# A change to a kernel

A Trainium2 kernel in raw Bass. Each change is traced through the code before it is run; then its result is given, and at the end why.

## The inputs

The reference program's inputs, by name, type and shape:

~~~text
x: float32 [16, 56, 128]
ctx_1024: float32 [16, 1500, 128]
mask_Bx1xSxS2_if1: int32 [16, 1, 56, 1500]
g_xattn: float32 [2]
g_ffn: float32 [2]
L0_xattn_Wv: float32 [8, 8]
L0_xattn_Wk: float32 [8, 8]
L0_xattn_Wq: float32 [8, 8]
L0_xattn_Wo: float32 [128, 128]
L0_xattn_bo: float32 [128]
L0_ffn_gate_w: float32 [128, 8]
L0_ffn_sh_gate: float32 [128, 256]
L0_ffn_sh_up: float32 [128, 256]
L0_ffn_sh_down: float32 [256, 128]
L0_ffn_rt_gate: float32 [8, 128, 256]
L0_ffn_rt_up: float32 [8, 128, 256]
L0_ffn_rt_down: float32 [8, 256, 128]
L1_xattn_Wq: float32 [1024, 128]
L1_xattn_bq: float32 [1024]
L1_xattn_Wkv: float32 [2048, 128]
L1_xattn_bkv: float32 [2048]
L1_xattn_Wo: float32 [128, 1024]
L1_xattn_bo: float32 [128]
L1_ffn_w_gate: float32 [512, 128]
L1_ffn_w_up: float32 [512, 128]
L1_ffn_w_down: float32 [128, 512]
~~~

## The kernel

This version passes the check below. Parts that the changes do not touch are left out, as marked.

~~~python
import concourse.bass as bass
from concourse import mybir
from contextlib import ExitStack
import math
import struct
F32 = mybir.dt.float32
F16 = mybir.dt.float16
BF16 = mybir.dt.bfloat16
I32 = mybir.dt.int32
ALU = mybir.AluOpType
ACT = mybir.ActivationFunctionType
AX = mybir.AxisListType
def wait(engine, semaphore, value):
    if not isinstance(value, int) or value > 0:
        engine.wait_ge(semaphore, value)
def flamingo_kernel(nc, x, ctx_in, mask, g_xattn, g_ffn,
                    wv0, wk0, wq0, wo0, bo0, gate_w, sh_gate, sh_up, sh_down, rt_gate, rt_up, rt_down,
                    wq1, bq1, wkv1, bkv1, wo1, bo1, w_gate, w_up, w_down, out):
    B, S, E = x.shape
# ... lines 20 to 23 left out
    KC = 12
    KP = S2 // KC
    ROWS = H * S
    NTOK = B * S
    TT = NTOK // 128
    HALF = NTOK // 2
    G = 4
    HG = H // G
    GC = HG * S
    T0 = 8
    R0 = 2 * S
    HALF_ROWS = ROWS // 2
# ... lines 36 to 39 left out
    T1 = ROWS // 128
# ... lines 41 to 54 left out
    EARLY = (B - 2) * S // 128
    ctx = ExitStack()
    with ctx:
# ... lines 58 to 60 left out
        def sem(name):
            if name not in sems:
                sems[name] = ctx.enter_context(nc.semaphore(name))
            return sems[name]
        ident = sb("ident", [128, 128])
        ident16 = sb("ident16", [128, 128], F16)
# ... lines 67 to 114 left out
        c_in = [sb(f"c_in{p}", [KP, KC, E]) for p in range(2)]
# ... lines 116 to 124 left out
        at = [0]
        def carve(shape, dt=F32):
            size = 1
            for n in shape[1:]:
                size *= n
            words = size if dt in (F32, I32) else (size + 1) // 2
            t = region[0:shape[0], at[0]:at[0] + words]
            at[0] += words
            assert at[0] <= REGION, at[0]
            if dt is not F32:
                t = t.bitcast(dt)
            if len(shape) > 2:
                dims = [f"d{n}" for n in range(len(shape) - 1)]
                t = t.rearrange(f"p ({' '.join(dims)}) -> p {' '.join(dims)}", **dict(zip(dims, shape[1:])))
            return t
        q0_flat = carve([97, B * ROWS + 128 - R0], F16)
        q0 = q0_flat[:, 0:B * ROWS].rearrange("q (b r) -> q b r", b=B)
        c_stack = [carve([97, G, KC, 128], F16) for _ in range(2)]
        hole_at = at[0]
        u0 = carve([128, 2, 2, R0])
        out0_w = carve([128, 4, 128])
        c_sum = [carve([KP, 8, 32]) for _ in range(2)]
        any_row = [carve([KP, S]) for _ in range(2)]
        u_raw = [carve([128, R0]) for _ in range(2)]
        inv_b = carve([128, R0])
        sum_3 = carve([KP, 3, E])
        sum_1 = carve([KP, E])
# ... lines 152 to 158 stand in the diff
        mask_bias = [m[:, 0:S2].rearrange("q (c k) -> q c k", c=KC) for m in mask_flat]
        before_p0 = at[0]
        p0 = carve([KP, KC, HALF_ROWS])
        after_p0 = at[0]
        c_pv = [carve([KP, KC, 8, 32]) for _ in range(2)]
        sum_6 = carve([KP, 6, E])
        spread_w = carve([128, 4, 32])
        at[0] = before_p0
# ... lines 167 to 173 left out
        at[0] = 0
# ... lines 175 to 179 left out
        queries_dead = at[0]
        d_w = carve([128, NE + 1, IC, 128])
        g_split = carve([128, NE + 1, 2, INNER0], F16)
        u_split = carve([128, NE + 1, 2, INNER0], F16)
        scores_dead = at[0]
        d_split = carve([128, NE + 1, 2, IC, 128], F16)
        at[0] = 0
        q1 = carve([128, 2, B, ROWS], F16)
# ... lines 188 to 198 stand in the diff
        u1 = carve([128, 2, ROWS])
        at[0] = before_p1
        a1_w = carve([128, H, 128])
        xs_split = carve([128, 2, NTOK], F16)
        xn_split = carve([128, 2, NTOK], F16)
        x_exp = [carve([128, 2, 512], F16) for _ in range(2)]
        hot_mask = [carve([128, 512], F16) for _ in range(2)]
        silu0 = carve([128, 2, 512])
        act0 = carve([128, 2, 512])
        act_split = [carve([128, 2, 512], F16) for _ in range(3)]
# ... lines 209 to 212 left out
        halves1 = [t.bitcast(F16).rearrange("p (n c k) -> p n c k", n=2, c=KC)
                   for t in (u_flat[:, tern_words:tern_words + KC * 128], wg_sb[:].rearrange("p n j h -> p (n j h)"))]
        w_tern, w_tern_t = (t.bitcast(BF16).rearrange("p (n j h) -> p n j h", n=3, j=JC)
                            for t in (g_flat[:, words:words + words // 2], u_flat[:, 0:words // 2]))
        at[0] = 0
        xq = carve([128, TT, E], BF16)
        xq_t = carve([128, TT, 128], BF16)
        hq = carve([128, 2, INNER1], BF16)
        hq_t = carve([128, 2, JC, 128], BF16)
# ... lines 222 to 227 stand in the diff
        T_BANK = 6
        def score_banks1(par, t):
            first = 3 * ((t + par) % 2)
            return bank[:, first:first + 3, 0:4 * KP]
        def pair(u):
            return bank[:, 3 + 2 * (u % 2):5 + 2 * (u % 2), :]
        def pair_flat(u, dt=F32):
            t = pair(u).rearrange("p a b -> p (a b)")
            return t if dt is F32 else t.bitcast(dt)
        def pair_chunks(u, cols):
# ... lines 238 to 244 left out
        def wait_ring0(pe, b, par, *what):
            k, at_b, at_par = RING0.index(what) - 2, b, par
            while True:
# ... lines 248 to 256 left out
                kind, n = RING0[k][:2]
# ... lines 258 to 263 left out
                elif kind == "prep":
                    pe.wait_ge(sem(f"ct_done0_{n}"), at_b + 2)
# ... lines 266 to 274 left out
        def wait_apart(engine, name, *waits):
            for semaphore, count in waits:
                wait(engine, semaphore, count)
            engine.sem_inc(sem(f"passed_{name}"), 1)
# ... lines 279 to 286 left out
        def per_use(b, par, n):
            if isinstance(b, int):
                return ((b - par) // 2 + 1) * n
            return (b - par) * (n // 2) + n
# ... lines 291 to 301 left out
        assert EARLY == TT - 1
        def in_bank_7(t):
            return bank[:, 7, 128 * (t % 4):128 * (t % 4 + 1)]
        def load(engine, name, pairs):
# ... lines 306 to 335 stand in the diff
            grp = 0 if t < GROUPS1[1][0] else 1
            first = GROUPS1[grp][0]
            if t == first:
                wait_apart(sp, "sp", (sem("pv_done1"), 4 * (b - 1) + 2 * grp + 2))
            wait_apart(sp, "sp", (sem("low_done1"), b * T1 + t + 1))
            sp.dma_start_transpose(p1[grp][:, 1, :, 128 * (t - first):128 * (t - first + 1)],
                                   halves1[(t + par) % 2][:, 1].rearrange("p c k -> p (c k)"))\
                .then_inc(turned1(b, par, t)[0], 16)
        def sync_inverse_out1(sp, b, par, grp):
            a, z = GROUPS1[grp]
            wait_apart(sp, "sp", (sem("inverse_row1"), 2 * b + grp + 1))
            sp.dma_start(inverse_rows[par, 128 * a:128 * z].rearrange("(t p) -> t p", p=128), inverse_row[0:z - a, :])\
                .then_inc(sem("inverse_out1"), 16)
        def sync_inverse_back1(sp, b, par, grp):
            a, z = GROUPS1[grp]
            wait_apart(sp, "sp", (sem("inverse_out1"), (2 * b + grp + 1) * 16))
            wait_apart(sp, "sp", (sem("u_scaled1"), 2 * b + grp))
            sp.dma_start(x_norm_t[:, 128 * a:128 * z],
# ... lines 354 to 362 stand in the diff
            load(sp, "in_x", [(x_tok[:], x.rearrange("b s e -> (b s) e").rearrange("(t p) e -> p t e", p=128))])
# ... lines 364 to 372 stand in the diff
                    load(sp, "in_w1", [(wo1_sb[:], wo1.rearrange("e (k p) -> e k p", p=128)),
                                       (wq1_sb[:], wq1.rearrange("(k p) e -> p k e", p=128))])
                    kv = wkv1.rearrange("(k two part d) e -> two part d k e", two=2, part=2, d=D1)
                    for two in range(2):
# ... lines 377 to 414 stand in the diff
            sync_inverse_out1(sp, B - 1, 1, 1)
            sync_inverse_back1(sp, B - 1, 1, 1)
# ... lines 417 to 426 left out
            pool.tensor_tensor(rstd[:, a:z], rstd[:, a:z], half_neg[:, a:z], ALU.pow).then_inc(sem("ln_rstd"), 1)
        def pool_high1(pool, b, par, t):
# ... lines 429 to 438 stand in the diff
                pool.memset(m[:], 0.0).then_inc(sem("const_0"), 1)
# ... lines 440 to 443 left out
            for m in (ident, ident16, ident_b):
# ... lines 445 to 462 left out
            pool.memset(c_split0[:], 0.0).then_inc(sem("pad0"), 1)
            for e in range(NE):
                pool.memset(expert_id[:, e:e + 1], float(e - NE)).then_inc(sem("const"), 1)
            for p in range(2):
# ... lines 467 to 475 stand in the diff
            def mask0(b, par):
                wait_apart(pool, "pool", (sem("mask_in"), (b + 1) * 32), (sem("max_done0"), (b - 1) * T0),
                           (sem("st0"), (b - 1) * (2 * NP)))
                pool.tensor_scalar(mask_bias[par][:], mask_in[:].rearrange("q (p c) -> q c p", c=KC),
                                   0.0, NEG, ALU.is_equal, ALU.mult).then_inc(sem("mask_done"), 1)
            def context_pv0(b, par):
                wait_apart(pool, "pool", (sem(f"ctx_in0_{par}"), per_use(b, par, 16)), (sem("pv_done0"), 2 * (b - 1)),
                           (sem("pv_const"), 4))
                pool.tensor_copy(c_pv[par][:, :, :, 1:17], c_in[par][:].rearrange("p c (j d) -> p c j d", d=16))\
                    .then_inc(sem("c_pv0"), 1)
            def context_sum0(b, par):
                pool.tensor_tensor(sum_6[:], c_in[par][:, 0:6, :], c_in[par][:, 6:12, :], ALU.add).then_inc(sem("sum_step0"), 1)
# ... lines 488 to 492 left out
                pool.tensor_tensor(c_sum[par][:, :, 1:17], sum_1[:].rearrange("p (j d) -> p j d", d=16),
                                   sum_3[:, 2, :].rearrange("p (j d) -> p j d", d=16), ALU.add).then_inc(sem("c_sum0"), 1)
# ... lines 495 to 524 left out
            def low_weights(third):
                part = slice(3 * third, 3 * third + 3)
                for n, (w, split) in enumerate(((g_w, g_split), (u_w, u_split))):
                    pool.wait_ge(sem("gu_high"), 2 * third + n + 1)
                    pool.tensor_tensor(split[:, part, 1, :], w[:, part, :], split[:, part, 0, :], ALU.subtract)\
                        .then_inc(sem("gu_low"), 1)
# ... lines 531 to 537 stand in the diff
                pool.wait_ge(sem("hot_mask"), r + 1)
# ... lines 539 to 549 left out
            pool_rstd(pool, 3, 2 * TT + 4, (4, TT))
# ... lines 551 to 558 stand in the diff
        def pe_norm_t(pe, layer):
            pe.wait_ge(sem("ln_norm"), TT * (layer + 1))
            wait(pe, sem("const"), 1)
# ... lines 562 to 567 left out
                pe.transpose(where(t), block_t[:, 128 * t:128 * (t + 1)], ident[:]).then_inc(sem("block_turned"), 1)
        def pe_norm_half(pe, tiles):
            pe.wait_ge(sem("ln_norm"), TT * 2 + tiles[-1] + 1)
            for t in tiles:
# ... lines 572 to 578 stand in the diff
                                 c_stack[par][0:96, t // 2, 4 * k:4 * k + 4, 0:KP], start=True, stop=True)
            last.then_inc(sem("scores0"), 1)
        def pe_neg0(pe, b, par, h, place):
            pe.wait_ge(sem("negc0"), b * 2 + (h + 1))
            for t in range(4):
                last = pe.matmul(place[:, 0, R0 * t:R0 * (t + 1)], negc[:, t:t + 1].broadcast_to((R0, 128)), ident16[0:R0, 0:R0],
                                 start=True, stop=True)
            if h == 0:
                last = pe.matmul(place[:, 1, 0:S], none_valid[:].broadcast_to((R0, 128)), ident16[0:R0, 0:S],
                                 start=True, stop=True)
            last.then_inc(sem("neg_turned0"), 1)
        def pe_st0(pe, b, par, h, i):
# ... lines 591 to 594 left out
            for n in range(2):
# ... lines 596 to 599 left out
                for g in range(2):
                    rows = HALF_ROWS * h + GC * g
# ... lines 602 to 604 left out
        def pe_pv0(pe, b, par, h, i):
            if i == 0:
                wait(pe, sem("u_raw0"), b * 2 + h)
                pe.wait_ge(sem("c_sum0"), b + 1)
# ... lines 609 to 630 left out
        def pe_prep0(pe, b, n, place):
            pe.wait_ge(sem("low0"), b + 1)
            if isinstance(b, int) and b == 0 and n == 0:
                pe.wait_ge(sem("const"), 3)
# ... lines 635 to 648 stand in the diff
            return bank[:, T_BANK, :].bitcast(F16)[:, 0:UC * 128]
        def pe_turn1(pe, b, par, t, u, after_proj=False):
            if u == 0:
                pe.wait_ge(sem("high_done1"), b * T1 + t + 1)
            wait(pe, sem("high_copied1"), 2 * (b * T1 + t) + u)
            if after_proj:
                pe.wait_ge(sem("block_done1"), b)
            if isinstance(b, int) and b == B - 1 and t in (3, 4) and u == 0:
                pe.wait_ge(sem("residual"), 2 * TT + (4 if t == 3 else EARLY))
            for c in range(UC):
                last = pe.transpose(turned_half1()[:, 128 * c:128 * (c + 1)], halves1[(t + par) % 2][:, 0, UC * u + c, :],
                                    ident16[:])
# ... lines 661 to 668 left out
            return bank[0:4, T_BANK, 384:512]
# ... lines 670 to 690 stand in the diff
            a, z = GROUPS1[grp]
            cols = 128 * (z - a)
            if first == 0:
                for t in (z - 2, z - 1):
                    pe.wait_ge(*turned1(b, par, t))
# ... lines 696 to 705 stand in the diff
        @block.tensor
        def _(pe):
            pe_norm_t(pe, 0)
            pe.wait_ge(sem("diag"), 3)
            pe.matmul(bank[:, 2, 0:E], block_diag[:, 0, :], block_diag[:, 1, :], start=True, stop=True)\
                .then_inc(sem("w0_made"), 1)
            pe.wait_ge(sem("in_w0"), 32)
            pe.transpose(bank[:, 3, 0:E], wo0_sb[:], ident[:]).then_inc(sem("w0_made"), 1)
            pe.wait_ge(sem("ln_t"), 2)
            pe.wait_ge(sem("w0_place"), G)
            for n in range(2 * H):
# ... lines 717 to 722 left out
                if n == 8:
                    pe.wait_ge(sem("w0_place"), G + 4)
# ... lines 725 to 784 left out
            def heads4(two, k, n, lhs, rhs, name):
                rows = slice(64 * two, 64 * two + 64)
# ... lines 787 to 795 left out
            pe.wait_ge(sem("residual"), TT)
# ... lines 797 to 802 left out
            for t in range(TT):
                last = pe.matmul(bank[:, 2, NE * t:NE * (t + 1)], x_norm_t[:, 128 * t:128 * (t + 1)],
# ... lines 805 to 817 stand in the diff
            def hot_rows(n):
                half, e = n // (NE + 1), n % (NE + 1)
                if e < NE:
                    a, z = FFN_HALVES[half]
                    r = half * NE + e
                    wait(pe, sem("hot_mask"), r)
# ... lines 824 to 844 left out
                last = pe.matmul(bank[:, 7, 2 * k:2 * k + 2], wk1_sb[:, k, :], bq1_pad[:, k, :], start=True, stop=True)
# ... lines 846 to 852 stand in the diff
                half, e = n // (NE + 1), n % (NE + 1)
# ... lines 854 to 863 left out
                wait(pe, sem("act0"), m - 1)
# ... lines 865 to 905 left out
            def layer1(b, par, first, last):
                for t in range(T1):
# ... lines 908 to 912 left out
                    has_turn = not (first and t == 0)
                    proj = t == T1 - 1 and par == 0 and not first
                    if t >= 5:
                        product = (b, par, 0, 3 * (t - 5), 3 * (t - 4))
                    elif t < 2:
                        product = (b - 1, 1 - par, 0, 3 * (t + 2), 3 * (t + 3))
# ... lines 919 to 934 stand in the diff
                    elif has_turn:
                        pe_turn1(pe, *turn, 0)
                    if has_product:
                        pe_pv1(pe, *product[:4], middle)
                    if has_turn:
                        pe_turn1(pe, *turn, 0 if proj else 1, proj)
                    if has_product and middle < product[4]:
                        pe_pv1(pe, *product[:3], middle, product[4])
                    if proj:
                        pe_turn1(pe, *turn, 1)
                    if last and t in (3, 4):
                        pe.wait_ge(sem("high_copied1"), 2 * (b * T1 + t))
# ... lines 947 to 953 left out
            def up1(t):
                wait(pe, sem("act1"), t - 1)
# ... lines 956 to 959 left out
            def down1(t):
# ... lines 961 to 969 left out
                wait(pe, sem("final"), t - 1)
                if t == 1:
                    pe.wait_ge(sem("residual"), 3 * TT)
# ... lines 973 to 992 left out
        def act_norm_t(act, layer):
            for n in range(2):
                act.wait_ge(sem("ln_turned"), TT * layer + (4 if n == 0 else TT))
                cols = 512 if n == 0 else NTOK - 512
                act.copy(x_norm_t[:, 512 * n:512 * n + cols], bank[:, n, 0:cols]).then_inc(sem("ln_t"), 1)
# ... lines 998 to 1001 left out
        def act_u0(act, b, par, h):
# ... lines 1003 to 1006 left out
            act.copy(u_raw[h][:], bank[:, U_BANK, 0:R0]).then_inc(sem("u_raw0"), 1)
# ... lines 1008 to 1015 left out
        def act_exp1(act, b, par, t):
            act.wait_ge(sem("max_done1"), b * T1 + t + 1)
            wait(act, sem("low_done1"), b * T1 + t - 1)
            wait(act, sem("inv_done1"), (b - 1) * T1 + t + 1)
            act.activation(e_row[(t + par) % 2][:].rearrange("p (a k) -> p a k", a=3), score_banks1(par, t), ACT.Exp,
                           bias=neg_shift[:, t:t + 1], accum_out=row_sum[:, t:t + 1]).then_inc(sem("exp_done1"), 1)
        def act_high1(act, b, par, t, u):
            grp = 0 if t < GROUPS1[1][0] else 1
            at = t - GROUPS1[grp][0]
            act.wait_ge(sem("turned_high1"), 2 * (b * T1 + t) + u + 1)
            if at == 0:
                wait(act, sem("pv_done1"), 4 * (b - 1) + 2 * grp + u + 1)
            act.copy(p1[grp][:, 0, UC * u:UC * (u + 1), 128 * at:128 * (at + 1)],
                     turned_half1().rearrange("p (c r) -> p c r", c=UC)).then_inc(sem("high_copied1"), 1)
        def act_inverse1(act, b, grp):
            act.wait_ge(sem("inverse_turned1"), 2 * b + grp + 1)
# ... lines 1032 to 1049 stand in the diff
        def _(act):
            def load_table(function):
# ... lines 1052 to 1072 left out
            act.copy(wo0_t[:], bank[:, 3, 0:E]).then_inc(sem("w0_sb"), 1)
            for n in range(2 * H):
# ... lines 1075 to 1078 left out
                if n == 10:
                    act.wait_ge(sem("w0_made"), 3)
                    act.copy(out0_w[:].rearrange("p a e -> p (a e)"), bank[:, 4, :]).then_inc(sem("w0_sb"), 1)
# ... lines 1082 to 1094 left out
            def gu_high(third):
                part = slice(3 * third, 3 * third + 3)
                for w, split in ((g_w, g_split), (u_w, u_split)):
                    act.copy(split[:, part, 0, :], w[:, part, :]).then_inc(sem("gu_high"), 1)
# ... lines 1099 to 1107 left out
            for n in range(2):
                act.copy(wo1_t[:, 4 * n:4 * n + 4, :].rearrange("p a b -> p (a b)"), bank[:, 3 + n, :]).then_inc(sem("w1_t"), 1)
            def heads_out(dst, two, k, n, name, scale):
                act.activation(dst[:].rearrange("p (k two) e -> p two k e", two=2)[:, two, 4 * k:4 * k + 4, :],
                               bank[:, n, :].rearrange("p (k e) -> p k e", k=4), ACT.Copy, scale=scale).then_inc(sem(name), 1)
# ... lines 1113 to 1119 stand in the diff
                heads_out(out1_w, two, k, n, "heads_sb", 1.0)
            act.wait_ge(sem("top"), 1)
# ... lines 1122 to 1131 left out
            for n in range(2):
                cols = 512 if n == 0 else NTOK - 512
# ... lines 1134 to 1136 left out
            for a, z in FFN_HALVES:
                act.copy(xs_split[:, 0, a:z], bank[:, 5 if a == 0 else 6, 0:z - a]).then_inc(sem("xs_t"), 1)
            def hot_mask_out(n):
                half, e = n // (NE + 1), n % (NE + 1)
                if e < NE:
# ... lines 1142 to 1144 left out
                    wait(act, sem("x_exp"), r - 1)
                    act.copy(hot_mask[r % 2][:, 0:z - a], bank[:, 0, 0:z - a]).then_inc(sem("hot_mask"), 1)
            def act_high(m):
                a, z = FFN_HALVES[m // (UNITS0 // 2)]
                act.wait_ge(sem("act0"), m + 1)
                wait(act, sem("down0"), m - 2)
                act.copy(act_split[m % 3][:, 0, 0:z - a], act0[:, m % 2, 0:z - a]).then_inc(sem("act_high"), 1)
# ... lines 1152 to 1167 left out
            act.copy(xn_split[:, 0, :], x_norm_t[:]).then_inc(sem("xn_t"), 1)
            for m in range(UNITS0):
                a, z = FFN_HALVES[m // (UNITS0 // 2)]
                act.wait_ge(sem("up0"), 2 * m + 1)
                wait(act, sem("act0"), m - 1)
# ... lines 1173 to 1180 left out
                if m in (19, 21):
                    for n in ((0, 1), (2,))[(m - 19) // 2]:
                        act.wait_ge(sem("w_turned"), n + 1)
                        act.copy(w_tern_t[:, n].rearrange("p a b -> p (a b)"), tern_turned(n)).then_inc(sem("w_t"), 1)
# ... lines 1185 to 1195 left out
                if n == 1:
                    block_out(1)
# ... lines 1198 to 1209 stand in the diff
                    if proj:
                        act_block1(act, b)
# ... lines 1212 to 1228 left out
            act.copy(xq_t[:, 0:EARLY].rearrange("p a b -> p (a b)"), bank[:, 4, 0:64 * EARLY].bitcast(BF16)).then_inc(sem("xq_t"), 1)
            def turned_h(t):
                act.wait_ge(sem("hq_turned"), t + 1)
                wait(act, sem("down1"), t - 1)
                if t == LATE_AT:
                    act.copy(xq_t[:, TT - 1, :], bank[:, 4 + t % 2, 256:320].bitcast(BF16)).then_inc(sem("xq_t"), 1)
                act.copy(hq_t[:, t % 2].rearrange("p a b -> p (a b)"), bank[:, 4 + t % 2, 0:256].bitcast(BF16))\
                    .then_inc(sem("hq_t"), 1)
            for t in range(TT):
                act.wait_ge(sem("up1"), 2 * t + 1)
                wait(act, sem("act1"), t - 1)
# ... lines 1240 to 1248 left out
        def dve_stats(dve, layer, tiles):
            for t in tiles:
                if layer == 0:
                    dve.wait_ge(sem("in_x"), 16)
                else:
                    dve.wait_ge(sem("residual"), TT * (layer - 1) + t + 1)
                dve.bn_stats(stats[:, t, :], x_tok[:, t, :]).then_inc(sem("ln_stats"), 1)
            for t in tiles:
                dve.wait_ge(sem("ln_stats"), TT * layer + t + 1)
                dve.bn_aggr(mean_var[:, t, :], stats[:, t, :]).then_inc(sem("ln_var"), 1)
        def dve_norm(dve, number, tiles):
            dve.wait_ge(sem("ln_rstd"), number + 1)
            for t in tiles:
                dve.tensor_scalar(x_norm[:, t, :], x_tok[:, t, :], mean_var[:, t, 0:1], rstd[:, t:t + 1],
                                  ALU.subtract, ALU.mult).then_inc(sem("ln_norm"), 1)
        def dve_residual(dve, turned, gate, tiles, where):
            dve.wait_ge(sem("block_turned"), turned)
            for t in tiles:
                dve.scalar_tensor_tensor(x_tok[:, t, :], where(t), tanh_g[:, gate:gate + 1], x_tok[:, t, :],
                                         ALU.mult, ALU.add).then_inc(sem("residual"), 1)
# ... lines 1269 to 1277 left out
        def dve_neg0(dve, b, par, h, place):
# ... lines 1279 to 1286 left out
            if h == 0:
                wait(dve, sem("pv_done0"), (b - 1) * 2)
                dve.tensor_copy(any_row[par][:], place[0:KP, 1, 0:S]).then_inc(sem("any_row0"), 1)
        def dve_inv0(dve, b, h, place):
            dve.wait_ge(sem("spread0"), b * 2 + (h + 1))
# ... lines 1292 to 1302 stand in the diff
            dve.tensor_reduce(neg_max[:, t:t + 1], score_banks1(par, t), AX.XY, ALU.max, negate=True)\
                .then_inc(sem("raw_max1"), 1)
            dve.wait_ge(sem("raw_max1"), b * T1 + t + 1)
            wait(dve, sem("exp_done1"), (b - 1) * T1 + t + 1)
# ... lines 1307 to 1310 left out
        def dve_scale1(dve, b, par, grp):
            a, z = GROUPS1[grp]
            dve.wait_ge(sem("pv_done1"), b * 4 + 2 * grp + 2)
            dve.wait_ge(sem("inverse1"), (b * 2 + grp + 1) * 16)
            if grp == 0 and par == 0:
                wait(dve, sem("projected1"), b)
            dve.tensor_tensor(u1[:, par, 128 * a:128 * z], bank[:, U_BANK, 0:128 * (z - a)], x_norm_t[:, 128 * a:128 * z],
                              ALU.mult).then_inc(sem("u_scaled1"), 1)
        def dve_low1(dve, b, par, t):
# ... lines 1320 to 1324 left out
            dve.tensor_tensor(half[:, 1, :, 0:KP], e_row[(t + par) % 2][:].rearrange("p (c k) -> p c k", c=KC),
                              half[:, 0, :, 0:KP], ALU.subtract).then_inc(sem("low_done1"), 1)
        @block.vector
        def _(dve):
# ... lines 1329 to 1360 left out
            for p in range(2):
                dve.memset(c_pv[p][:, :, :, 0:1], 1.0).then_inc(sem("pv_const"), 1)
                dve.memset(c_sum[p][:, :, 0:1], float(KC)).then_inc(sem("pv_const"), 1)
            for n in range(2 * H):
                h, half = n // 2, n % 2
                dve.wait_ge(sem("q0_high"), n + 1)
                low = q0[64:96, 8 * half:8 * half + 8, S * h:S * (h + 1)]
# ... lines 1368 to 1374 stand in the diff
            dve_neg0(dve, 0, 0, 0, pair(0))
            dve_max0(dve, 0, 0, 4)
            def layer0(b, par, first, last):
                for h in range(2):
# ... lines 1379 to 1382 left out
                    if not first:
# ... lines 1384 to 1416 left out
            dve.wait_ge(sem("route"), 6)
# ... lines 1418 to 1425 stand in the diff
                    .then_inc(sem("xs_t"), 1)
            for third in range(3):
                part = slice(3 * third, 3 * third + 3)
                dve.wait_ge(sem("d_high"), third + 1)
                dve.scalar_tensor_tensor(d_split[:, part, 1].rearrange("p e c h -> p e (c h)"),
                                         d_w[:, part].rearrange("p e c h -> p e (c h)"), W_SCALE,
                                         d_split[:, part, 0].rearrange("p e c h -> p e (c h)"), ALU.mult, ALU.subtract)\
# ... lines 1433 to 1437 left out
            def act_low(m):
                a, z = FFN_HALVES[m // (UNITS0 // 2)]
                dve.wait_ge(sem("act_high"), m + 1)
                dve.tensor_tensor(act_split[m % 3][:, 1, 0:z - a], act0[:, m % 2, 0:z - a], act_split[m % 3][:, 0, 0:z - a],
                                  ALU.subtract).then_inc(sem("act_low"), 1)
# ... lines 1443 to 1468 left out
            for m in range(UNITS0):
# ... lines 1470 to 1476 left out
                wait(dve, sem("act_low"), m - 1)
# ... lines 1478 to 1487 left out
            for n in range(2 * H):
# ... lines 1489 to 1491 left out
                dve.scalar_tensor_tensor(q1[:, 1][part], bank[:, n % 4, 0:HALF].rearrange("p (b s) -> p b s", s=S),
                                         q_bias[:, h:h + 1], q1[:, 0][part], ALU.add, ALU.subtract).then_inc(sem("q1_low"), 1)
# ... lines 1494 to 1498 left out
            for half in halves1:
                for n in range(2):
                    dve.memset(half[:, n, :, KP:128], 0.0).then_inc(sem("const_set"), 1)
# ... lines 1502 to 1522 left out
            def quantise(call, a, z):
# ... lines 1524 to 1537 left out
                dve.tensor_tensor(x, x, scale.unsqueeze(2).broadcast_to((128, z - a, E)), ALU.mult).then_inc(sem("xq_s"), 1)
# ... lines 1539 to 1551 left out
            for t in range(TT):
# ... lines 1553 to 1576 left out
                wait(dve, sem("hq_turned"), t - 1)
# ... lines 1578 to 1599 left out
~~~

## The check

Each version is built for the chip and then run in the instruction-level simulator with its race detector on. The run must end, and the outputs must be finite and agree with the reference within bounds. A version can fail by a data race, a semaphore race, a deadlock, NaN or inf, wrong values, a read of memory that it has not written, or a refusal by the build. The simulator fills memory that was never written with NaN and refuses most reads of bytes that still belong to an earlier tile. The race detector takes semaphore waits and drains, with what follows from them, as order. Queue order serves between TensorE's matmuls and transposes, except in the row-tile case below; on another engine it does not order a compute instruction's write after an earlier compute instruction's read, whatever the distance. It also counts as data races, when nothing orders them, two engines on one PSUM bank and 32-partition quadrant, reads included; two matmuls from different row tiles of one tiling mode into one bank and quadrant; and two Pool instructions in which different Q7 cores both read or both write the same 16 partitions, the cores being counted from each operand's start partition. A wait on an engine's compute instruction covers its earlier compute instructions. Most reads of SBUF or PSUM bytes last written under another tensor's name are refused, padding included.

## Change 1, to the kernel above

~~~diff
--- before.py
+++ after.py
@@ -152,7 +152,7 @@
         split_at = B * ROWS + H * 128
         assert at[0] <= split_at
         at[0] = split_at
-        c_split0 = carve([128, KC, G, 2, 32], F16)
+        c_split0 = carve([128, KC, 2, G, 32], F16)
         c_t0 = carve([128, 2, KC, 128], F16)
         mask_in = carve([R0, S2], I32)
         mask_flat = [carve([R0, S2 + 4], BF16) for _ in range(2)]
@@ -188,11 +188,11 @@
         out1_w = carve([128, H, 128])
         assert queries_dead <= (B - 3) * ROWS // 2 and scores_dead <= hole_at
         assert at[0] == split_at
-        c_split1 = carve([128, 2, KC, E], F16)
-        c_keep1 = [carve([128, 2, KC, E], F16)[0:KP],
+        c_split1 = carve([128, KC, 2, E], F16)
+        c_keep1 = [carve([128, KC, 2, E], F16)[0:KP],
                    g_w[:].rearrange("p e i -> p (e i)")[0:KP, 0:KC * E].bitcast(F16)
-                   .rearrange("p (n c e) -> p n c e", c=KC, n=2)]
-        c_t1 = [carve([128, 2, KC, 128], F16) for _ in range(2)]
+                   .rearrange("p (c n e) -> p c n e", c=KC, n=2)]
+        c_t1 = [carve([128, KC, 2, 128], F16) for _ in range(2)]
         GROUPS1 = [(0, 4), (4, T1)]
         before_p1 = at[0]
         p1 = [carve([128, 2, KC, 128 * (b - a)], F16) for a, b in GROUPS1]
@@ -222,6 +222,7 @@
         silu1 = carve([128, 2, INNER1])
         act1 = carve([128, 2, INNER1])
         inverse_row = place[0:4].rearrange("p g d -> p (g d)")
+        split_rows = nc.dram_tensor("split_rows", [B, KP, KC, 2, E], F16, kind="Internal").ap()
         inverse_rows = nc.dram_tensor("inverse_rows", [2, ROWS], F32, kind="Internal").ap()
         bank = ctx.enter_context(nc.psum_tensor("bank", [128, 8, 512], F32))
         U_BANK = 7
@@ -306,30 +307,31 @@
             for dst, src in pairs:
                 few = src.shape[-1] * src.shape[0] <= 1024 or len(src.shape) == 2 and src.shape[1] <= 8
                 engine.dma_start(dst, src, allow_slow_non_contiguous=few).then_inc(sem(name), 16)
-        def sync_load_context(sp, layer, b, par):
-            if layer == 0:
-                wait_apart(sp, "sp", (sem("low0"), b - 1))
-                wait_apart(sp, "sp", (sem("c_sum0"), b - 1))
-            else:
-                wait_apart(sp, "sp", (sem("split_done1"), b - 1))
-            sp.dma_start(c_in[par][:], ctx_in[b].rearrange("(p c) e -> p c e", c=KC))\
-                .then_inc(sem(f"ctx_in{layer}_{par}"), 16)
+        def sync_load_context(sp, b, par):
+            wait_apart(sp, "sp", (sem("low0"), b - 1))
+            wait_apart(sp, "sp", (sem("c_sum0"), b - 1))
+            sp.dma_start(c_in[par][:], ctx_in[b].rearrange("(p c) e -> p c e", c=KC)).then_inc(sem(f"ctx_in0_{par}"), 16)
         def sync_load_mask(sp, b):
             wait_apart(sp, "sp", (sem("mask_done"), b))
             for two in range(2):
                 sp.dma_start(mask_in[two * S:(two + 1) * S, :], mask[b, 0]).then_inc(sem("mask_in"), 16)
         def sync_stack(sp, b, par):
             wait_apart(sp, "sp", (sem("st0"), (b - 1) * (2 * NP)))
-            for g in range(G):
-                if g % 2 == 0:
-                    wait_apart(sp, "sp", (sem(f"ct_done0_{g // 2}"), b + 1))
-                rows = 64 * (g % 2)
-                sp.dma_start(c_stack[par][0:64, g], c_t0[rows:rows + 64, g // 2]).then_inc(sem(f"stack{par}_{g}"), 16)
-                sp.dma_start(c_stack[par][64:96, g], c_t0[rows:rows + 32, g // 2]).then_inc(sem(f"stack{par}_{g}"), 16)
+            for n in range(2):
+                wait_apart(sp, "sp", (sem(f"ct_done0_{n}"), b + 1))
+                for g in range(G):
+                    for at in ((0, 64), (32,))[n]:
+                        sp.dma_start(c_stack[par][at:at + 32, g], c_t0[32 * g:32 * g + 32, n])\
+                            .then_inc(sem(f"stack{par}_{g}"), 16)
+        def sync_split_out(sp, b):
+            wait_apart(sp, "sp", (sem("low0"), b + 1))
+            sp.dma_start(split_rows[b], c_split0[0:KP].rearrange("p c n g d -> p c n (g d)")).then_inc(sem("split_out0"), 16)
+        def sync_split_in(sp, b):
+            wait_apart(sp, "sp", (sem("c_turned1"), 16 * b))
+            sp.dma_start(c_split1[0:KP], split_rows[b]).then_inc(sem("split_in1"), 16)
         def sync_keep(sp, b, par):
-            wait_apart(sp, "sp", (sem("split_done1"), b + 1))
             wait_apart(sp, "sp", (sem("pv_done1"), 4 * (b - 1)))
-            sp.dma_start(c_keep1[par], c_split1[0:KP]).then_inc(sem("kept1"), 16)
+            sp.dma_start(c_keep1[par], split_rows[b]).then_inc(sem(f"kept1_{par}"), 16)
         def turned1(b, par, t):
             return sem(f"turned1_{(t + par) % 2}"), 56 * (b - par) + 16 * ((T1 * par + t) // 2 + 1)
         def sync_turn1(sp, b, par, t):
@@ -354,9 +356,9 @@
                          inverse_rows[par, 128 * a:128 * z].unsqueeze(0).broadcast_to((128, 128 * (z - a))))\
                 .then_inc(sem("inverse1"), 16)
         def sync_turn_context1(sp, b, par):
-            wait_apart(sp, "sp", (sem("split_done1"), b + 1))
+            wait_apart(sp, "sp", (sem("split_in1"), 16 * (b + 1)))
             wait_apart(sp, "sp", (sem("scores1"), (b - 1) * T1))
-            sp.dma_start_transpose(c_t1[par].rearrange("p n c k -> p (n c) k"), c_split1.rearrange("p n c e -> p (n c e)"))\
+            sp.dma_start_transpose(c_t1[par].rearrange("p c n k -> p (c n) k"), c_split1.rearrange("p c n e -> p (c n e)"))\
                 .then_inc(sem("c_turned1"), 16)
         @block.sync
         def _(sp):
@@ -364,9 +366,9 @@
             for n, w in enumerate((wq0, wk0, wv0)):
                 sp.dma_start(w8[:, n, :], w.unsqueeze(0).broadcast_to((H, D0, D0))).then_inc(sem("in_w8"), 16)
             load(sp, "in_w0", [(wo0_sb[:], wo0), (bo0_col[:], bo0.rearrange("(e o) -> e o", o=1))])
-            sync_load_context(sp, 0, 0, 0)
+            sync_load_context(sp, 0, 0)
             sync_load_mask(sp, 0)
-            sync_load_context(sp, 0, 1, 1)
+            sync_load_context(sp, 1, 1)
             def layer0(b, par, first, last):
                 if last:
                     sp.wait_ge(sem("st0"), (B - 3) * 2 * NP)
@@ -377,38 +379,42 @@
                         load(sp, "in_w1", [(wk1_sb[64 * two:64 * two + 64], kv[two, 0]),
                                            (wv1_sb[64 * two:64 * two + 64], kv[two, 1])])
                 else:
+                    sync_split_out(sp, b + 1)
                     if not (isinstance(b, int) and b + 2 >= B):
-                        sync_load_context(sp, 0, b + 2, par)
+                        sync_load_context(sp, b + 2, par)
                     sync_stack(sp, b + 1, 1 - par)
                     if not (isinstance(b, int) and b + 2 >= B):
                         sync_load_mask(sp, b + 2)
+            sync_split_out(sp, 0)
             sync_stack(sp, 0, 0)
             sync_load_mask(sp, 1)
             batches(sp, layer0)
-            sp.wait_ge(sem("c_sum0"), B)
-            sync_load_context(sp, 1, 0, 0)
-            sync_load_context(sp, 1, 1, 1)
+            sp.wait_ge(sem("split_out0"), 16 * B)
+            sp.wait_ge(sem("ct_turned0"), 2 * B)
+            sync_split_in(sp, 0)
             sp.wait_ge(sem("st0"), B * 2 * NP)
             load(sp, "in_down0", [
                 (d_w[:, 0:NE].rearrange("p e c h -> p (e c) h"), rt_down.rearrange("e (c p) h -> p (e c) h", p=128)),
                 (d_w[:, NE], sh_down.rearrange("(c p) h -> p c h", p=128))])
+            sync_turn_context1(sp, 0, 0)
+            sync_split_in(sp, 1)
             sp.wait_ge(sem("w_tern"), 3)
             sync_keep(sp, 0, 0)
             def layer1(b, par, first, last):
-                if not (isinstance(b, int) and b + 2 >= B):
-                    sync_load_context(sp, 1, b + 2, par)
+                if not last:
+                    sync_turn_context1(sp, b + 1, 1 - par)
                 for t in range(T1):
                     sync_turn1(sp, b, par, t)
                     if t == 1 and not first:
                         sync_inverse_out1(sp, b - 1, 1 - par, 1)
                     if t == 2 and not first:
                         sync_inverse_back1(sp, b - 1, 1 - par, 1)
+                    if t == 4:
+                        sync_inverse_out1(sp, b, par, 0)
                     if t == 5:
-                        sync_inverse_out1(sp, b, par, 0)
-                    if t == 6:
                         sync_inverse_back1(sp, b, par, 0)
-                    if t == 2 and not last:
-                        sync_turn_context1(sp, b + 1, 1 - par)
+                    if t == 3 and not (isinstance(b, int) and b + 2 >= B):
+                        sync_split_in(sp, b + 2)
                     if t == GROUPS1[1][0] and not last:
                         sync_keep(sp, b + 1, 1 - par)
             batches(sp, layer1)
@@ -429,10 +435,6 @@
             wait_apart(pool, "pool", (sem("exp_done1"), b * T1 + t + 1), (sem("turned_high1"), 2 * (b * T1 + t - 1)))
             pool.tensor_copy(halves1[(t + par) % 2][:, 0, :, 0:KP], e_row[(t + par) % 2][:].rearrange("p (c k) -> p c k", c=KC))\
                 .then_inc(sem("high_done1"), 1)
-        def pool_context1(pool, b, par):
-            pool.wait_ge(sem("high1"), b + 1)
-            pool.tensor_tensor(c_split1[0:KP, 1], c_in[par][:], c_split1[0:KP, 0], ALU.subtract)\
-                .then_inc(sem("split_done1"), 1)
         @block.gpsimd
         def _(pool):
             for m in (bq1_pad, ident, ident16, ident_b, expert_row, spread_w, row_of):
@@ -467,9 +469,10 @@
                 pool.memset(mask_flat[p][:, S2:S2 + 4], 0.0).then_inc(sem("pad0"), 1)
             pool.wait_ge(sem("pad0"), 3)
             def split0(b, par):
-                wait_apart(pool, "pool", (sem(f"ctx_in0_{par}"), per_use(b, par, 16)), (sem("ct_turned0"), 2 * b))
+                wait_apart(pool, "pool", (sem(f"ctx_in0_{par}"), per_use(b, par, 16)), (sem("ct_turned0"), 2 * b),
+                           (sem("split_out0"), 16 * b))
                 source = c_in[par][:].rearrange("p c (g d) -> p c g d", g=G)
-                high, low = c_split0[0:KP, :, :, 0, :], c_split0[0:KP, :, :, 1, :]
+                high, low = c_split0[0:KP, :, 0], c_split0[0:KP, :, 1]
                 pool.tensor_copy(high, source).then_inc(sem("high0"), 1)
                 pool.wait_ge(sem("high0"), b + 1)
                 pool.tensor_tensor(low, source, high, ALU.subtract).then_inc(sem("low0"), 1)
@@ -531,7 +534,6 @@
             low_weights(0)
             low_weights(1)
             pool_rstd(pool, 1, TT, (0, TT))
-            pool_context1(pool, 0, 0)
             low_weights(2)
             def expert_tokens(r):
                 a, z = FFN_HALVES[r // NE]
@@ -551,8 +553,6 @@
             def layer1(b, par, first, last):
                 for t in range(T1):
                     pool_high1(pool, b, par, t)
-                    if t == 2 and not last:
-                        pool_context1(pool, b + 1, 1 - par)
             batches(pool, layer1)
             pool_rstd(pool, 4, 3 * TT, (0, EARLY))
             pool_rstd(pool, 5, 3 * TT + EARLY, (EARLY, TT))
@@ -572,7 +572,7 @@
                 pe.transpose(in_bank_7(t), x_norm[:, t, :], ident[:]).then_inc(sem("ln_turned"), 1)
         def pe_rows0(pe, b, par, t):
             if t % 2 == 0:
-                pe.wait_ge(sem(f"stack{par}_{t // 2}"), per_use(b, par, 32))
+                pe.wait_ge(sem(f"stack{par}_{t // 2}"), per_use(b, par, 48))
             wait(pe, sem("max_done0"), b * T0 + t)
             for k in range(3):
                 last = pe.matmul(bank[:, k, 0:4 * KP], q0_flat[0:96, bass.ds(b * ROWS + R0 * t, 128)],
@@ -635,14 +635,8 @@
             into = place.rearrange("p a b -> p (a b)").bitcast(F16)
             for c in range(KC):
                 last = pe.transpose(into[:, 128 * c:128 * (c + 1)],
-                                    c_split0[:, c, 2 * n:2 * n + 2].rearrange("p g two d -> p (g two d)"), ident16[:])
+                                    c_split0[:, c, n].rearrange("p g d -> p (g d)"), ident16[:])
             last.then_inc(sem("ct_turned0"), 1)
-        def pe_prep(pe):
-            for n in range(2):
-                pe.wait_ge(sem("split_done1" if n else "high1"), 1)
-                for c in range(KC):
-                    last = pe.transpose(pair_flat(n, F16)[:, 128 * c:128 * (c + 1)], c_split1[:, n, c, :], ident16[:])
-                last.then_inc(sem("ct_turned1"), 1)
         def projected1():
             return bank[:, T_BANK, 0:2 * S]
         def turned_half1():
@@ -670,21 +664,17 @@
         def pe_inverse1(pe, b, par, grp):
             a, z = GROUPS1[grp]
             pe.wait_ge(sem("inv_done1"), b * T1 + z)
-            pe.wait_ge(sem("high_copied1"), 2 * (b * T1 + (T1 if grp == 1 else GROUPS1[0][1])))
-            if grp == 0 and isinstance(b, int) and b == B - 1:
-                pe.wait_ge(sem("residual"), 2 * TT + EARLY)
+            pe.wait_ge(sem("high_copied1"), 2 * (b * T1 + (T1 - 1 if grp == 1 and not (isinstance(b, int) and b == B - 1)
+                                                            else T1 if grp == 1 else 3)))
             pe.transpose(inverse_turned()[0:z - a], row_inv[:, par, a:z], ident[:]).then_inc(sem("inverse_turned1"), 1)
         def pe_scores1(pe, b, par, t):
             if t == 0:
-                if isinstance(b, int) and b == 0:
-                    pe.wait_ge(sem("ct_done1"), 2)
-                else:
-                    pe.wait_ge(sem("c_turned1"), b * 16)
+                pe.wait_ge(sem("c_turned1"), 16 * (b + 1))
             wait(pe, sem("exp_done1"), b * T1 + t - 1)
             for k in range(3):
                 for ql, cl in ((0, 0), (0, 1), (1, 0)):
                     last = pe.matmul(score_banks1(par, t)[:, k, :], q1[:, ql, b, 128 * t:128 * (t + 1)],
-                                     c_t1[par][:, cl, 4 * k:4 * k + 4, 0:KP],
+                                     c_t1[par][:, 4 * k:4 * k + 4, cl, 0:KP],
                                      start=(ql == 0 and cl == 0), stop=(ql == 1))
             last.then_inc(sem("scores1"), 1)
         def pe_pv1(pe, b, par, grp, first, end):
@@ -696,10 +686,10 @@
                 pe.wait_ge(sem("high_copied1"), 2 * (b * T1 + z))
                 wait(pe, sem("u_scaled1"), 2 * b + grp)
                 if grp == 0:
-                    pe.wait_ge(sem("kept1"), (b + 1) * 16)
+                    pe.wait_ge(sem(f"kept1_{par}"), per_use(b, par, 16))
             for c in range(first, end):
                 for cl, pl in ((0, 0), (0, 1), (1, 0)):
-                    last = pe.matmul(bank[:, U_BANK, 0:cols], c_keep1[par][:, cl, c, :], p1[grp][0:KP, pl, c, :],
+                    last = pe.matmul(bank[:, U_BANK, 0:cols], c_keep1[par][:, c, cl, :], p1[grp][0:KP, pl, c, :],
                                      start=(c == 0 and cl + pl == 0), stop=(c == KC - 1 and cl == 1))
                 if c in (UC - 1, KC - 1):
                     last.then_inc(sem("pv_done1"), 1)
@@ -805,13 +795,11 @@
                                  gate_w_sb[:], start=True, stop=True)
             last.then_inc(sem("logits"), 1)
             pe.wait_ge(sem("heads_sb"), 8)
-            pe_prep(pe)
             pe.wait_ge(sem("one_hot"), 1)
             for t in range(TT):
                 last = pe.transpose(bank[0:NE, t // 4, 128 * (t % 4):128 * (t % 4 + 1)], one_hot[:, t, :], ident[:])
             last.then_inc(sem("hot_turned"), 1)
             pe.wait_ge(sem("x_scored"), 1)
-            pe.wait_ge(sem("ct_done1"), 1)
             for t in range(TT):
                 last = pe.transpose(in_banks_56(t), x_norm[:, t, :], ident[:])
             last.then_inc(sem("xs_turned"), 1)
@@ -846,7 +834,6 @@
             for k in range(8):
                 last = pe.matmul(bank[:, 7, H:H + 1], wo1_t[:, k, :], bv1_col[:, k:k + 1], start=(k == 0), stop=(k == 7))
             last.then_inc(sem("w1_bias"), 1)
-            pe.wait_ge(sem("ct_done1"), 2)
             pe.wait_ge(sem("xs_t"), 4)
             for m in range(UNITS0):
                 n, ic = m // IC, m % IC
@@ -919,16 +906,16 @@
                     else:
                         product = (b - 1, 1 - par, 1, 4 * (t - 2), 4 * (t - 1))
                     has_product = t >= 5 or not first
-                    middle = product[4] if t == 1 else product[3] + (3 if t == 5 else 2)
-                    if t == 1 and not first:
+                    middle = product[4] if t == 1 else product[3] + (3 if t in (0, 4) else 2)
+                    if t == 0 and not first:
                         pe_inverse1(pe, b - 1, 1 - par, 1)
-                    if t == 5:
+                    if t == 4:
                         pe_inverse1(pe, b, par, 0)
-                    if t in (1, 5) and has_product:
+                    if t in (0, 4) and has_product:
                         pe_pv1(pe, *product[:4], product[3] + 1)
                         product = (*product[:3], product[3] + 1, product[4])
-                    if t in (1, 5) and (t == 5 or not first):
-                        pe.wait_ge(sem("inverse_row1"), 2 * b + t // 5)
+                    if t == 4 or t == 0 and not first:
+                        pe.wait_ge(sem("inverse_row1"), 2 * b + t // 4)
                     if proj:
                         pe.wait_ge(sem("high_copied1"), 2 * (b * T1 + t - 1))
                         pe_proj1(pe, b)
@@ -1032,18 +1019,11 @@
             wait(act, sem("inverse_out1"), (2 * b + grp) * 16)
             a, z = GROUPS1[grp]
             act.copy(inverse_row[0:z - a], inverse_turned()[0:z - a]).then_inc(sem("inverse_row1"), 1)
-        def act_split1(act, b, par):
-            act.wait_ge(sem(f"ctx_in1_{par}"), per_use(b, par, 16))
-            if not (isinstance(b, int) and b == 0):
-                act.wait_ge(sem("ct_turned1"), 2)
-                wait(act, sem("c_turned1"), 16 * (b - 1))
-                act.wait_ge(sem("kept1"), 16 * b)
-            act.copy(c_split1[0:KP, 0], c_in[par][:]).then_inc(sem("high1"), 1)
         def act_context0(act, b, par, n, place):
             act.wait_ge(sem("ct_turned0"), 2 * b + n + 1)
             if not (isinstance(b, int) and b == 0):
-                for g in (2 * n, 2 * n + 1):
-                    act.wait_ge(sem(f"stack{1 - par}_{g}"), per_use(b - 1, 1 - par, 32))
+                for g in range(G):
+                    act.wait_ge(sem(f"stack{1 - par}_{g}"), per_use(b - 1, 1 - par, 48))
             act.copy(c_t0[:, n].rearrange("p c k -> p (c k)"),
                      place.rearrange("p a b -> p (a b)").bitcast(F16)[:, 0:KC * 128]).then_inc(sem(f"ct_done0_{n}"), 1)
         @block.scalar
@@ -1113,7 +1093,6 @@
             for i, (k, two, n) in enumerate(((0, 0, 7), (0, 1, 2), (1, 0, 0), (1, 1, 1))):
                 act.wait_ge(sem("heads_made"), i + 1)
                 heads_out(a1_w, two, k, n, "heads_sb", SCALE1)
-            act_split1(act, 0, 0)
             act_norm_t(act, 1)
             for i, (k, two, n) in enumerate(((0, 0, 3), (0, 1, 4), (1, 0, 5), (1, 1, 6))):
                 act.wait_ge(sem("heads_made"), i + 5)
@@ -1198,12 +1177,10 @@
             load_table(ACT.Exp)
             def layer1(b, par, first, last):
                 for t in range(T1):
-                    if t == 1 and not first:
+                    if t == 0 and not first:
                         act_inverse1(act, b - 1, 1)
-                    if t == 5:
+                    if t == 4:
                         act_inverse1(act, b, 0)
-                    if t == 1 and not last:
-                        act_split1(act, b + 1, 1 - par)
                     turn = (b, par, t - 1) if t > 0 else (b - 1, 1 - par, T1 - 1)
                     has_turn = not (first and t == 0)
                     proj = t == T1 - 1 and par == 0 and not first
@@ -1292,11 +1269,11 @@
             if not (isinstance(b, int) and b == 0 and h == 0):
                 dve.wait_ge(sem("u_done0"), b * 2 + h)
             dve.reciprocal(inv_b[:], place[:, 0, 0:R0]).then_inc(sem("inv0"), 1)
-        def dve_context(dve, layer, halves):
+        def dve_context(dve, halves):
             for n in halves:
-                dve.wait_ge(sem(f"ct_turned{layer}"), n + 1)
-                dve.tensor_copy((c_t0 if layer == 0 else c_t1[0])[:, n].rearrange("p c k -> p (c k)"),
-                                pair_flat(n, F16)[:, 0:KC * 128]).then_inc(sem(f"ct_done0_{n}" if layer == 0 else "ct_done1"), 1)
+                dve.wait_ge(sem("ct_turned0"), n + 1)
+                dve.tensor_copy(c_t0[:, n].rearrange("p c k -> p (c k)"),
+                                pair_flat(n, F16)[:, 0:KC * 128]).then_inc(sem(f"ct_done0_{n}"), 1)
         def dve_max1(dve, b, par, t):
             dve.wait_ge(sem("scores1"), b * T1 + t + 1)
             wait(dve, sem("max_done1"), (b - 1) * T1 + t + 1)
@@ -1368,7 +1345,7 @@
                 dve.tensor_tensor(low, bank[64:96, n % 3, 0:HALF].rearrange("p (b s) -> p b s", s=S), low,
                                   ALU.subtract).then_inc(sem("q0_low"), 1)
                 if n == 20:
-                    dve_context(dve, 0, (0, 1))
+                    dve_context(dve, (0, 1))
             dve.wait_ge(sem("const_set"), 4)
             for t in range(4):
                 dve_max0(dve, 0, 0, t)
@@ -1418,8 +1395,6 @@
             dve.wait_ge(sem("ln_turned"), 2 * TT)
             dve.tensor_tensor(x_norm[:], x_norm[:], score[:].unsqueeze(2).broadcast_to((128, TT, E)), ALU.mult)\
                 .then_inc(sem("x_scored"), 1)
-            dve_context(dve, 1, (1,))
-            dve_context(dve, 1, (0,))
             dve.wait_ge(sem("xs_t"), 2)
             for a, z in FFN_HALVES:
                 dve.tensor_tensor(xs_split[:, 1, a:z], bank[:, 5 if a == 0 else 6, 0:z - a], xs_split[:, 0, a:z], ALU.subtract)\
~~~

### Trace

1. The hunks, in the diff's order.
   - `c_split0` becomes [128, KC, 2, G, 32]. `c_split1`, `c_keep1` and `c_t1` take chunk before half.
   - New DRAM `split_rows` [B, KP, KC, 2, E].
   - SP: layer 1 context loads go. `sync_stack` issues three 32-row DMAs per g. `sync_split_out` and `sync_split_in` are new; `sync_keep` loses its `split_done1` wait and reads `split_rows[b]`; `kept1` becomes `kept1_{par}`.
   - SP layer 1: context turn at the top, `sync_split_in` at t=3, inverse out/back at t=4/5.
   - Pool: `pool_context1` goes; `split0` also waits `split_out0`.
   - PE: `pe_rows0` waits 48; `pe_prep` and the `ct_done1` waits go; `pe_inverse1` moves to t=0/4 with new counts, and its `residual` wait goes.
   - ACT: `act_split1` goes; `act_context0` waits for all stacks; inverse copies move.
   - DVE: `dve_context` serves layer 0 only.

2. Is the stack still high, low, high? Each transpose takes `c_split0[:, c, n]`, 4*32 = 128 columns, so partition 32g+d of `c_t0[:, n]` holds half n. High goes to 0 and 64, low to 32. That is three DMAs, 48 per (par, g). `per_use(b, par, 48)` gives 48 for b=0 or 1, 96 for b=2, and (b-par)*24+48 in a loop. All are full totals.

3. May `c_t0` be overwritten early? `act_context0` waits for every g of batch b-1 at 48, so all twelve DMAs have landed. Every stack g now needs both `ct_done0` values, so PE must issue both preps of a batch before its rows t=0. RING0 and PE's layer 0 order are left out; nothing printed shows the reverse.

4. Do split rows deadlock or mix? `sync_split_out(0)` precedes stack 0. `split0(1)` waits `split_out0` >= 16 and `ct_turned0` >= 2. `layer0(0)` issues out 1 after `low0` >= 2, whose input was loaded in the prologue. In a middle trip, out b+1 needs `split0(b+1)`, which needs out b, issued one trip earlier. The DMAs on `split_out0` are therefore serial. The last batch's out is issued in the next-to-last trip.

5. Who wrote `c_split1` before its transpose reads 128 partitions? Rows 0:KP come from `sync_split_in`. The rest keeps `pool.memset(c_split0[:], 0.0)`: both carves start at `split_at`, hold KC*256 F16 elements and belong to `region`, so the name agrees. Before the first in, SP waits `split_out0` >= 16*B and `ct_turned0` >= 2*B, so the DMA reads, PE reads and Pool writes are over.

6. Is the first write of `c_t1[0]` too early? The input shapes give S=56, H=16, ROWS=896, T1=7. From `split_at`, `c_t1[0]` covers words 3072 to 4608, formerly `mask_in` and `mask_flat`. The wait `st0` >= B*2*NP stands before it on SP. The mask reader in `pe_st0` is left out, but `mask0` itself waits `st0` before rewriting. `before_p0` is 3072+2*S2+4 from the start, past 4608 when KP >= 64; KP's value is not printed. `c_t1[1]` is written after `w_tern` >= 3, in the feed-forward.

7. Layer 1 ping-pong: context turn b+1 waits `split_in1` >= 16(b+2) and `scores1` >= 7b, so batch b-1, the former user of that slot, is finished. `sync_split_in(b+2)` waits `c_turned1` >= 16(b+2), so `c_split1` has been read. PE scores of b wait 16(b+1). Keep b+1 waits `pv_done1` >= 4b. All transposes printed are on SP, one stream, so the Trainium skill's corruption between two transpose streams does not arise.

8. Banks after `pe_prep` is gone. Banks 3 to 6 were last read by the head copies; PE has `wait_ge(sem("heads_sb"), 8)`, which covers banks 3, 4, 5 and 6. The removed `ct_done1` waits outside `pe_scores1` guarded only the banks of the removed transposes.

9. Inverse counts in bank 6. At t=0, PE has issued turns through tile 5 of b-1; the wait 2*(7(b-1)+6) covers both halves of it. At t=4 turns reach tile 2; the wait 2*(7b+3) covers it. Afterwards PE waits `inverse_row1` at 2b for t=0 and 2b+1 for t=4, before the next turn. Group 1 of batch B-1 keeps T1.

10. Products: at t=0 chunks 6, then 7 to 8, `middle` 9. At t=4 chunks 8, then 9 to 10, then 11. At t=5, 0 to 1 then 2. No chunk is lost. ACT at t=4 waits `inverse_out1` >= 32b, issued at SP t=1. SP t=5 waits `u_scaled1` >= 2b, whose products end at PE t=4. No cycle appears.

11. Does the removed `residual` wait open bank 6 in the last batch? `pe_turn1` for B-1, tile 3 still waits `residual` >= 2*TT+4, but `pe_inverse1` now runs before it in step 4. If the hidden lines at step 3 put block tiles in bank 6, DVE may be reading there. The inverse still waits `inv_done1` >= 7b+4, a DVE increment by its name, and a wait covers that engine's earlier instructions. Whether `dve_residual` for tiles 0 to 3 stands before tile 3's inverse on DVE is left out, so this stays open. Keeping the old count 2*TT+EARLY at t=4 could have been circular.

12. Weighing: the data path, counts and banks in printed lines close. The riskiest new access is the last batch's `pe_inverse1` write to bank 6 against DVE's residual read, closed only if `pe.wait_ge(sem("inv_done1"), b * T1 + z)` covers that read. Should it not, a PSUM race would come first. The forecast is a narrow pass.

Verdict before the run: it passes the check (chance of passing: 56 in 100).

### Result

The version failed with a data race.

~~~text
PsumBankConflict: PSUM bank conflict (core 0): DVE READ(bank) and the earlier PE WRITE(bank) both use PSUM bank 6, partitions 0-31, and nothing orders them: the earlier instruction is PE instruction #7837 and engine DVE is only synchronized with PE instructions through #7827.
Prior Instruction I-5906 :  PE Matmult wait:S[high_copied1]>=216 out=[dt.float32@bank_set+3456:[[4096, 4], [1, 128]]] in=[dt.float32@ident_set:[[128, 128], [1, 128]], dt.float32@row_inv_set+7:[[14, 128], [1, 4]]] start_tensor_calc=True stop_tensor_calc=True is_transpose=True tile_size=(128, 32) tile_position=(0, 0)  update:S[inverse_turned1]++1
Current Instruction I-9172 : DVE TensorScalarPtr wait:S[block_turned]>=18 out=[dt.float32@x_tok_set:[[896, 128], [1, 128]]] in=[dt.float32@bank_set+3072:[[4096, 128], [1, 128]], dt.float32@tanh_g_set+1:[[4, 128], [1, 1]], dt.float32@x_tok_set:[[896, 128], [1, 128]]] op0=AluOpType.mult reverse0=False op1=AluOpType.add reverse1=False apply_transpose=False is_tensor_scalar_addr=False is_scalar_tensor_tensor=True is_tensor_tensor_scan=False negate_second_output=False  update:S[residual]++1
~~~

## Trying a fix

Step 11 found it. `high_copied1` >= 216 is 2 * (15 * 7 + 3): group 0 of batch B - 1 = 15. `block_turned` >= 18 is the residual read of tile 0. `inv_done1` does not cover it; `pe_inverse1` needs `residual` >= 2 * TT + 4.

~~~diff
--- before.py
+++ after.py
@@ -667,4 +667,6 @@
             pe.wait_ge(sem("high_copied1"), 2 * (b * T1 + (T1 - 1 if grp == 1 and not (isinstance(b, int) and b == B - 1)
                                                             else T1 if grp == 1 else 3)))
+            if grp == 0 and isinstance(b, int) and b == B - 1:
+                pe.wait_ge(sem("residual"), 2 * TT + 4)
             pe.transpose(inverse_turned()[0:z - a], row_inv[:, par, a:z], ident[:]).then_inc(sem("inverse_turned1"), 1)
         def pe_scores1(pe, b, par, t):
~~~

The inverse transpose now follows the four DVE reads of bank 6. The count 2 * TT + 4 is the one that `pe_turn1` for tile 3 already demands later in the same step, so a deadlock is unlikely; the old 2 * TT + EARLY might have been circular. The main risk is a second fault that this one hid, in the tail of layer 1 or in the left-out order of DVE. A pass is likely. Chance of passing: 82 in 100.

The patched version passed the check.

The message and this pass bear out that the residual read of bank 6 had to precede group 0's inverse transpose in the last batch; nothing was run on a chip. The message names only the read of tile 0. That tiles 1 to 3 lie in bank 6 too is inferred from the count 2 * TT + 4, since the lines that place and read them are left out. The wait cures the fault at its place and restores, with the smaller count, a wait that the change had deleted. The earlier inverse and the rest of the change stay; in the last batch alone PE may wait a little sooner than at tile 3's turn. No hunk was tested alone.

## Why change 1 failed

The rule that decides is one engine at a time per PSUM bank and quadrant, reads included. It stands in the check and on the Trainium skill's PSUM page, by which an overlap on silicon raises `PSUM_COLLISION` and corrupts reads. Before the change the inverse ran at t=5, behind tile 3's turn and its own `residual` wait for `2 * TT + EARLY`; the move and the deletion took away both.

The trace in hindsight. Step 11 found the place and then left it open, and step 12 turned an open question into a pass. It leaned on "The inverse still waits `inv_done1` >= 7b+4" as a possible cover without a line placing the residual reads before that increment. The printed code spoke against relying on it: the old kernel held `residual` at 2*TT+EARLY in `pe_inverse1` beside its own `inv_done1` wait, and `pe_turn1` still holds 2*TT+4 for tile 3 in the same `T_BANK`. Both suggest a reader of bank 6 up to that count, and the t=4 call precedes that turn.

Step 9 counted only ACT's copies from bank 6 and so did not treat DVE as a reader there. The remark that the old count "could have been circular" at t=4 fits the printed code: the wait under `if last and t in (3, 4):` stands after the inverse and the turn in its step, and `pe_turn1` asks for EARLY only at tile 4. The patched version waits for 2*TT+4 instead, and its pass shows no second fault behind this one.

To carry over. When a PSUM write moves earlier and loses a semaphore wait, find another wait that stands before the write in its new place and covers the same reader. A surviving wait on a later write to that bank suggests that the reader is still there but does not protect the moved write.
